# A change to a kernel

A Trainium2 kernel in raw Bass. Each change is traced through the code before it is run; then its result is given, and at the end why.

## The inputs

From the reference program:

~~~python
kernel_name = 'mk_conv_attn_hybrid_d2_conv_nchw512_r4_4c7895'
~~~

The reference program's inputs, by name, type and shape:

~~~text
x: float32 [4, 128, 16, 16]
L0_conv_wq: float32 [16, 128]
L0_conv_bq: float32 [16]
L0_conv_wk: float32 [16, 128]
L0_conv_bk: float32 [16]
L0_conv_wv: float32 [128, 128]
L0_conv_bv: float32 [128]
L0_conv_gamma: float32 [1]
L1_attn_Wk: float32 [128, 128]
L1_attn_Wq: float32 [128, 128]
L1_attn_Wv: float32 [128, 128]
L1_ffn_gate_w: float32 [8, 128]
L1_ffn_w1: float32 [8, 512, 128]
L1_ffn_b1: float32 [8, 512]
L1_ffn_w2: float32 [8, 128, 512]
L1_ffn_b2: float32 [8, 128]
~~~

## The kernel

This version passes the check below. Parts that the changes do not touch are left out, as marked.

~~~python
import numpy as np
import concourse.bass as bass
from concourse import mybir
from concourse.alu_op_type import AluOpType as ALU
from contextlib import ExitStack
B, C, H, W = 4, 128, 16, 16
TOK = H * W
T = B * TOK
HALF = T // 2
NHALF = T // HALF
C8 = C // 8
QK = 2 * C8
HEADS, DK = 8, 16
E, HID = 8, 512
MT = HID // 128
K2N = 2
K8 = W // K2N
WQ, W4 = 4, 4
TILES = HALF // 128
EPS = 1e-5
GR, HR = 4, 4
BIG = 1e38
RSQRT_MAGIC = float(0x5F3759DF - (1 << 22))
ID0, AVG0, CEN0, ONE0, ROW0, INDEX0, CONSTS = 0, 128, 256, 384, 448, 449, 457
def hybrid_program(nc, x_in, convw, convb, bv, gamma, attw, gate, w1, w2, b1, b2, consts, out):
    f32, f32r, i32 = mybir.dt.float32, mybir.dt.float32r, mybir.dt.int32
    ACT = mybir.ActivationFunctionType
    AX = mybir.AxisListType
    comb_rows_dram = nc.dram_tensor("comb_rows", (NHALF, E, HALF), f32, kind="Internal").ap()
    with ExitStack() as ctx:
        def sb(name, shape, dt=f32):
            return ctx.enter_context(nc.sbuf_tensor(name, shape, dt))
        def sem(name):
            return ctx.enter_context(nc.semaphore(name))
        cst = sb("cst", [128, CONSTS])
        ident, avg, cen = cst[:, ID0:ID0 + 128], cst[:, AVG0:AVG0 + 128], cst[:, CEN0:CEN0 + 128]
# ... lines 37 to 48 left out
        w1h = [sb(f"w1h{e}", [128, HID], f32r) for e in range(E)]
# ... lines 50 to 55 left out
        dev = sb("dev", [128, T])
# ... lines 57 to 60 left out
        G = room[:, 4096:4096 + GR * HALF].rearrange("p (g t) -> p g t", g=GR)
        part = room[:, 6144:7168].rearrange("p (s t) -> p s t", s=2)
        A = room[:, 0:2048].rearrange("p (k w v) -> p w k v", k=K8, w=W)
        S = room[:, 2048:4096].rearrange("p (q w k v) -> p q w k v", q=WQ, w=W4, k=K8)
        vT = room[:, 4096:5120].rearrange("p (k c) -> p k c", c=C)
        cq = room[0:32 + C8, 5120:7168].rearrange("p (b w h k) -> p b w h k", b=B, w=W, h=H)
        ck = room[0:32 + C8, 7168:7680].rearrange("p (b n) -> p b n", b=B)
        nv, ny, na = (sb(n, [128, TILES]) for n in ("nv", "ny", "na"))
        cmax = sb("cmax", [128, WQ, W4 * K8])
        csum = sb("csum", [128, WQ, W4, K8])
        crcp = sb("crcp", [128, WQ, W4, K8])
        kT = [sb(f"kT{g}", [128, T]) for g in range(2)]
        qT = [sb(f"qT{g}", [128, T]) for g in range(2)]
        vpad = sb("vpad", [128, T // 128, HEADS, 32])
        nmx = sb("nmx", [128, 2, T // 128, 128])
        probs = sb("probs", [128, 2, 4, 2, TOK])
# ... lines 77 to 82 left out
        g_gap, g_exp, g_sum, g_rcp = (sb(n, [128, TILES]) for n in ("g_gap", "g_exp", "g_sum", "g_rcp"))
# ... lines 84 to 86 left out
        x2l = sb("x2l", [128, T], f32r)
        PS = ctx.enter_context(nc.psum_tensor("PS", [128, 8, 512], f32))
        x_in_s = [sem(f"x_in{p}") for p in range(NHALF)]
        convb_in, bv_in, czero, tzero = sem("convb_in"), sem("bv_in"), sem("czero"), sem("tzero")
        convw_in, attw_in, cst_in = sem("convw_in"), sem("attw_in"), sem("cst_in")
        w1_in, w2_in = [sem(f"w1_in{e}") for e in range(E)], [sem(f"w2_in{s}") for s in range(2)]
        w1h_ready, w1l_ready = sem("w1h_ready"), sem("w1l_ready")
        proj_done, cq_ready, ck_ready = sem("proj_done"), sem("cq_ready"), sem("ck_ready")
        vT_done, vT_ready, energy_done = sem("vT_done"), sem("vT_ready"), sem("energy_done")
        cmax_ready, shifted, exp_ready = sem("cmax_ready"), sem("shifted"), sem("exp_ready")
# ... lines 97 to 99 left out
        centered, dev_ready, sq_ready = sem("centered"), sem("dev_ready"), sem("sq_ready")
        var_done, spread_done, rstd_ready, xn_ready = sem("var_done"), sem("spread_done"), sem("rstd_ready"), sem("xn_ready")
        qkv_done, act_kq_ready, dve_kq_ready = sem("qkv_done"), sem("act_kq_ready"), sem("dve_kq_ready")
        v_done, v_ready, vzero = sem("v_done"), sem("v_ready"), sem("vzero")
        raw_done, max_ready = sem("raw_done"), sem("max_ready")
        nmT_done, nmT_ready = sem("nmT_done"), sem("nmT_ready")
        score_done, prob_ready, paired, pv_done = sem("score_done"), sem("prob_ready"), sem("paired"), sem("pv_done")
        rcp_ready, att_ready, t2_ready = sem("rcp_ready"), sem("att_ready"), sem("t2_ready")
        logits_done, x2h_ready, x2l_ready = sem("logits_done"), sem("x2h_ready"), sem("x2l_ready")
        gstep, gap_ready, gexp_ready, comb_ready = sem("gstep"), sem("gap_ready"), sem("gexp_ready"), sem("comb_ready")
# ... lines 110 to 115 left out
        def cols(p):
            return slice(p * HALF, (p + 1) * HALF)
        RAW_BANKS = [(4, 5), (6, 7)]
        SCORE_HEADS = [[(0, 1), (2, 3)], [(0, 1, 2), (3,)]]
        SCORE_BANKS = [[(0, 1), (2, 3)], [(4, 5, 6), (4,)]]
        PV_BANK = [6, 7, 7, 7]
        NMT_BANK = [2, 4]
        VISITS = NHALF * E
        LAG = 3
        STEPS = MT * VISITS
        WEIGH_LAG = 8
        GATING_LAG = [0, 1]
        CEN_BANK = [0, 1, 4, 4]
        VAR_BANK = [2, 3, 5, 5]
        KQ_BANK = [(4, 5, 6, 7), (0, 1, 2, 3)]
        V_BANK = [0, 6]
        U_BANK, Y_BANK, GATE_BANK = (0, 1), (2, 3), (3, 4)
        GATING = [0, 32]
        RAW0, RAW_STEPS, SCORES, UNIT_STEPS, ATTEND_LAST, NORM = 1, 8, 10, 4, 25, 26
        G_LOGITS, G_ORDER, G_EXP, G_WEIGHTS, G_ROWS = 0, 1, 2, 2, 4
        COMB_AFTER = [3, 11]
        LAST_UNIT = 7
        def raw_slot(n):
            r = n - RAW0
            return (TILES + r // 2, r % 2) if 0 <= r < RAW_STEPS else None
        def scores_unit(n):
            u, rest = divmod(n - SCORES, UNIT_STEPS)
            return 4 + u if rest == 0 and 0 <= u < 4 else None
        def attend_unit(n):
            return LAST_UNIT if n == ATTEND_LAST else scores_unit(n - UNIT_STEPS) if n < ATTEND_LAST else None
        def weigh_visit(n):
            for k in range(VISITS):
                if n == MT * k + WEIGH_LAG + (GATING_LAG[k // E] if k % E == 0 else 0):
                    return k
            return None
        @block.sync
        def _(sp):
            for p in range(NHALF):
                sp.dma_start(x_sb[:, cols(p)], x_in[:, cols(p)]).then_inc(x_in_s[p], 16)
            sp.dma_start(cst[:, :], consts).then_inc(cst_in, 16)
            sp.dma_start(attw_sb[:, :], attw).then_inc(attw_in, 16)
            for e in range(2):
                sp.dma_start(w1raw[e][:, :], w1[:, e * HID:(e + 1) * HID]).then_inc(w1_in[e], 16)
            sp.dma_start(gate_sb[:, :], gate).then_inc(cst_in, 16)
            sp.dma_start(b2_sb[:, :], b2).then_inc(cst_in, 16)
            sp.dma_start(b1_sb[:, :], b1).then_inc(cst_in, 16)
            def comb_everywhere(p, part):
                if part == 0:
                    sp.wait_ge(combT_ready, p + 1)
                    sp.dma_start(comb_rows_dram[p], combT[:, cols(p)]).then_inc(comb_out, 16)
                    sp.wait_ge(comb_out, 16 * (p + 1))
                for e in range(E)[part * E // 2:(part + 1) * E // 2]:
                    if p:
                        sp.wait_ge(part_ready, e + 1)
                    sp.dma_start(combB[:, e, :], comb_rows_dram[p, e, :].partition_broadcast(128))\
                        .then_inc(combB_in[e], 16)
            for e in range(2, E):
                sp.dma_start(w1raw[e][:, :], w1[:, e * HID:(e + 1) * HID]).then_inc(w1_in[e], 16)
            for n in range(2):
                half = slice(n * E // 2, (n + 1) * E // 2)
                sp.dma_start(w2_sb[:, half, :], w2[:, half, :]).then_inc(w2_in[n], 16)
            for p in range(NHALF):
                comb_everywhere(p, 0)
                comb_everywhere(p, 1)
            for p in range(NHALF):
                sp.wait_ge(acc_done, E * (p + 1))
                sp.dma_start(out[:, cols(p)], t2[:, cols(p)]).then_inc(out_sent, 16)
            sp.wait_ge(out_sent, 16 * NHALF)
        @block.gpsimd
        def _(pool):
            nc.gpsimd.memset(room[0:32 + C8, 5120:7680], 0.0).then_inc(czero, 1)
            nc.gpsimd.memset(vpad[:, :, :, :], 0.0).then_inc(vzero, 1)
            nc.gpsimd.memset(nmx[:, :, :, :], 0.0).then_inc(vzero, 1)
            for q in range(WQ):
                pool.wait_ge(crcp_ready, q + 1)
                a = A[:, q * W4:(q + 1) * W4, :, :]
                nc.gpsimd.tensor_tensor(a, a, crcp[:, q].unsqueeze(3).broadcast_to([128, W4, K8, W]), ALU.mult)\
                    .then_inc(A_ready, 1)
            def low_weights(e):
                pool.wait_ge(w1h_ready, e + 1)
                nc.gpsimd.tensor_tensor(w1l[e][:, :], w1raw[e][:, :], w1h[e][:, :].bitcast(f32), ALU.subtract)\
                    .then_inc(w1l_ready, 1)
            def pair(u, s):
                heads = SCORE_HEADS[u // 4][s]
                pool.wait_ge(prob_ready, 2 * u + s + 1)
                if u >= 2:
                    pool.wait_ge(pv_done, u - 1)
                j = slice(heads[0], heads[-1] + 1)
                nc.gpsimd.tensor_tensor(pairs[:, u % 2, j, :], probs[:, u % 2, j, 0, :], probs[:, u % 2, j, 1, :],
                                        ALU.add).then_inc(paired, 1)
            def accumulate(k, s, p):
                pool.wait_ge(part_ready, k + 1)
                if not (isinstance(k, int) and k == 0):
                    pool.wait_ge(acc_done, k)
                nc.gpsimd.tensor_tensor(t2[:, cols(p)], t2[:, cols(p)], part[:, s, :], ALU.add).then_inc(acc_done, 1)
            pool.wait_ge(rstd_ready, 2)
            for e in range(E):
                low_weights(e)
            for u in range(4):
                for s in range(2):
                    pair(u, s)
            for n in range(STEPS):
                if scores_unit(n):
                    for s in range(2):
                        pair(scores_unit(n), s)
                if n >= WEIGH_LAG and n % MT == 0:
                    k = (n - WEIGH_LAG) // MT
                    accumulate(k, k % 2, k // E)
            for k in range(VISITS - WEIGH_LAG // MT, VISITS):
                accumulate(k, k % 2, 1)
        @block.scalar
        def _(act):
            act.dma_start(convw_sb[:, :], convw).then_inc(convw_in, 16)
            act.dma_start(convb_sb[:, :], convb).then_inc(convb_in, 16)
            act.dma_start(bv_sb[:, :], bv.partition_broadcast(128)).then_inc(bv_in, 16)
            act.dma_start(gamma_sb[:, :], gamma.partition_broadcast(128)).then_inc(bv_in, 16)
            act.wait_ge(tzero, 1)
            nc.scalar.activation(table[0:1, 0:1], table[0:1, 0:1], ACT.Exp).then_inc(table_loaded, 1)
            act.wait_ge(convb_in, 16)
            act.wait_ge(czero, 1)
            for p in range(NHALF):
                act.wait_ge(proj_done, p + 1)
                pair = slice(2 * p, 2 * p + 2)
                nc.scalar.activation(cq[0:C8, pair, :, :, 0].rearrange("c b w h -> c (b w h)"), PS[64:64 + C8, p, :],
# ... lines 240 to 242 left out
            def conv_exp(q):
                act.wait_ge(shifted, q + 1)
                nc.scalar.activation(A[:, q * W4:(q + 1) * W4, :, :], S[:, q], ACT.Exp).then_inc(exp_ready, 1)
            def load_table(function):
                nc.scalar.activation(table[0:1, 0:1], cst[0:1, 0:1], function).then_inc(table_loaded, 1)
            def norm_square(n):
                act.wait_ge(centered, n + 1)
                nc.scalar.activation(sq[:, cols(n % 2)], PS[:, CEN_BANK[n], :], ACT.Square).then_inc(sq_ready, 1)
            def high_weights(e):
                act.wait_ge(w1_in[e], 16)
                nc.scalar.activation(w1h[e][:, :], w1raw[e][:, :], ACT.Copy).then_inc(w1h_ready, 1)
            def heads_out(p, n):
                g = n // 2
                act.wait_ge(qkv_done, 4 * p + n + 1)
                src = PS[:, KQ_BANK[p][n], :]
                if n % 2 == 0:
                    nc.scalar.activation(kT[g][:, cols(p)], src, ACT.Copy).then_inc(act_kq_ready, 1)
                else:
                    nc.scalar.activation(qT[g][:, cols(p)], src, ACT.Identity, bias=row16).then_inc(act_kq_ready, 1)
            def values_out(p):
                act.wait_ge(v_done, p + 1)
                act.wait_ge(vzero, 2)
                dst = vpad[:, TILES * p:TILES * (p + 1), :, :].rearrange("p t h c -> p (t h c)")\
                    .rearrange("p (th r) -> p th r", r=64)
                src = PS[:, V_BANK[p], :].rearrange("p (th r) -> p th r", r=32)
                for par in range(2):
                    nc.scalar.activation(dst[:, :, 48 * par:48 * par + DK], src[:, :, DK * par:DK * (par + 1)], ACT.Copy)\
                        .then_inc(v_ready, 1)
            def exps(u, s):
                p = u // 4
                heads, banks = SCORE_HEADS[p][s], SCORE_BANKS[p][s]
                act.wait_ge(score_done, 2 * u + s + 1)
                if u >= 2:
                    act.wait_ge(pv_done, u - 1)
                nc.scalar.activation(probs[:, u % 2, heads[0]:heads[-1] + 1, :, :].rearrange("p a b c -> p (a b c)"),
                                     PS[:, banks[0]:banks[-1] + 1, :].rearrange("p a b -> p (a b)"), ACT.Exp,
                                     scale=DK ** -0.5).then_inc(prob_ready, 1)
            def gate_exp(p):
                act.wait_ge(gap_ready, p + 1)
                nc.scalar.activation(g_exp[:, :], g_gap[:, :], ACT.Exp).then_inc(gexp_ready, 1)
            def gelu(n):
                c = MT * (n // MT % E) + n % MT
                act.wait_ge(up_done, n + 1)
                if n >= GR:
                    act.wait_ge(down_done, n - GR + 1)
                nc.scalar.activation(G[:, n % GR, :], PS[:, U_BANK[n % 2], :], ACT.Gelu, bias=b1_sb[:, c:c + 1])\
                    .then_inc(gelu_done, 1)
# ... lines 290 to 298 left out
            norm_square(1)
            act.wait_ge(cst_in, 64)
            for n in range(2):
                heads_out(0, n)
            values_out(0)
            for u in range(4):
                for s in range(2):
                    exps(u, s)
            for n in range(3):
                heads_out(1, n)
            norm_square(2)
            heads_out(1, 3)
            values_out(1)
            load_table(ACT.Gelu)
            for n in range(STEPS):
                if scores_unit(n):
                    for s in range(2):
                        exps(scores_unit(n), s)
                gelu(n)
                if n == NORM:
                    norm_square(3)
                for p in range(NHALF):
                    g = n - GATING[p]
                    if g == G_EXP:
                        gate_exp(p)
        @block.vector
        def _(dve):
            nc.vector.memset(table[0:1, 0:1], 0.0).then_inc(tzero, 1)
            dve.wait_ge(convb_in, 16)
            dve.wait_ge(czero, 1)
            for p in range(NHALF):
                dve.wait_ge(proj_done, p + 1)
                pair = slice(2 * p, 2 * p + 2)
                nc.vector.tensor_scalar(cq[32:32 + C8, pair, :, :, 1].rearrange("c b w h -> c (b w h)"),
                                        PS[96:96 + C8, p, :], convb_sb[96:96 + C8, 0:1], None, ALU.add).then_inc(cq_ready, 1)
                nc.vector.tensor_scalar(ck[0:C8, pair, :], PS[0:C8, p, 0:TOK].rearrange("c (b n) -> c b n", b=2),
                                        convb_sb[0:C8, 0:1], None, ALU.add).then_inc(ck_ready, 1)
            def values(i):
                dve.wait_ge(vT_done, i + 1)
                nc.vector.tensor_tensor(vT[:, 4 * i:4 * i + 4, :],
                                        PS[:, 4 + i, :].rearrange("p (a c) -> p a c", c=C),
                                        bv_sb[:, :].unsqueeze(1).broadcast_to([128, 4, C]), ALU.add).then_inc(vT_ready, 1)
            def shift(q):
                e = PS[:, q, :].rearrange("p (g v) -> p g v", v=W)
# ... lines 343 to 366 left out
            def conv_add(p):
                dve.wait_ge(conv_done, 2 * (p + 1))
                if p == 0:
                    for q in range(NHALF):
                        dve.wait_ge(x_in_s[q], 16)
                nc.vector.scalar_tensor_tensor(
                    t1[:, cols(p)].rearrange("p (b n) -> p b n", b=2), PS[:, 4 + 2 * p:6 + 2 * p, 0:TOK],
                    gamma_sb[:, 0:1], x_sb[:, cols(p)].rearrange("p (b n) -> p b n", b=2),
                    ALU.mult, ALU.add).then_inc(t1_ready, 1)
            steps = [0]
            def then(ins):
                steps[0] += 1
                ins.then_inc(gstep, 1)
                dve.wait_ge(gstep, steps[0])
            def norm_dev(n):
                dve.wait_ge(sq_ready, n + 1)
                nc.vector.tensor_copy(dev[:, cols(n % 2)], PS[:, CEN_BANK[n], :]).then_inc(dev_ready, 1)
            def norm_rstd(n):
                dve.wait_ge(var_done, n + 1)
                then(nc.vector.tensor_scalar(nv[:, :], PS[:, VAR_BANK[n], 0:TILES], 0.5, 0.5 * EPS, ALU.mult, ALU.add))
                then(nc.vector.tensor_scalar(ny[:, :].bitcast(i32), nv[:, :].bitcast(i32), -0.5, RSQRT_MAGIC,
                                             ALU.mult, ALU.add))
                for k in range(3):
                    then(nc.vector.tensor_tensor(na[:, :], ny[:, :], ny[:, :], ALU.mult))
                    then(nc.vector.scalar_tensor_tensor(na[:, :], na[:, :], -1.0, nv[:, :], ALU.mult, ALU.mult))
                    last = nc.vector.scalar_tensor_tensor(ny[:, :], na[:, :], 1.5, ny[:, :], ALU.add, ALU.mult)
                    if k < 2:
                        then(last)
                last.then_inc(rstd_ready, 1)
            def norm_out(n):
                dve.wait_ge(spread_done, n + 1)
                nc.vector.tensor_tensor(xn[:, cols(n % 2)], dev[:, cols(n % 2)], PS[:, VAR_BANK[n], :],
                                        ALU.mult).then_inc(xn_ready, 1)
            def heads_out(n):
                g = n // 2
                dve.wait_ge(qkv_done, n + 1)
                src = PS[:, KQ_BANK[0][n], :]
                if n % 2 == 0:
                    nc.vector.tensor_copy(kT[g][:, cols(0)], src).then_inc(dve_kq_ready, 1)
                else:
                    nc.vector.tensor_scalar(qT[g][:, cols(0)], src, row16, None, ALU.add).then_inc(dve_kq_ready, 1)
            def raw_max(t, s):
                dve.wait_ge(raw_done, 2 * t + s + 1)
                if t < TILES:
                    banks = RAW_BANKS[s]
                    src = PS[:, banks[0]:banks[1] + 1, :].rearrange("p b (g m) -> p b g m", g=2)
                    dst = nmx[:, :, t, :].rearrange("p g (j c) -> p j g c", c=32)[:, 2 * s:2 * s + 2, :, DK]
                else:
                    src = PS[:, 4:8, 0:TOK]
                    dst = nmx[:, s, t, :].rearrange("p (j c) -> p j c", c=32)[:, :, DK]
                nc.vector.tensor_reduce(dst, src, AX.X, ALU.max, negate=True).then_inc(max_ready, 1)
            def image_max_rows(b):
                tok = slice(b * TOK, (b + 1) * TOK)
                for g in range(2):
                    dve.wait_ge(nmT_done, 2 * b + g + 1)
                    nc.vector.tensor_tensor(kT[g][:, tok], kT[g][:, tok], PS[:, NMT_BANK[b] + g, 0:TOK], ALU.add)\
                        .then_inc(nmT_ready, 1)
            def max_rows():
                for g in range(2):
                    dve.wait_ge(nmT_done, 4 + g + 1)
                    nc.vector.tensor_tensor(kT[g][:, cols(1)], kT[g][:, cols(1)], PS[:, 4 + g, :], ALU.add)\
                        .then_inc(nmT_ready, 1)
            def attend(b):
                tok = slice(b * TOK, (b + 1) * TOK)
                dve.wait_ge(pv_done, 2 * (b + 1))
                nc.vector.reciprocal(att[:, b % 2, :], PS[:, PV_BANK[b], TOK:2 * TOK]).then_inc(rcp_ready, 1)
                dve.wait_ge(rcp_ready, b + 1)
                nc.vector.tensor_tensor(att[:, b % 2, :], PS[:, PV_BANK[b], 0:TOK], att[:, b % 2, :], ALU.mult)\
                    .then_inc(att_ready, 1)
                dve.wait_ge(att_ready, b + 1)
                nc.vector.tensor_tensor(t2[:, tok], t1[:, tok], att[:, b % 2, :], ALU.add).then_inc(t2_ready, 1)
            def split_x2(p):
                dve.wait_ge(xn_ready, NHALF + p + 1)
                nc.vector.tensor_copy(x2h[:, cols(p)], xn[:, cols(p)]).then_inc(x2h_ready, 1)
                dve.wait_ge(x2h_ready, p + 1)
                nc.vector.tensor_tensor(x2l[:, cols(p)], xn[:, cols(p)], x2h[:, cols(p)].bitcast(f32), ALU.subtract)\
                    .then_inc(x2l_ready, 1)
            def spread(v):
                return v.unsqueeze(2).broadcast_to([128, TILES, E])
            def top_logits(p):
                dve.wait_ge(logits_done, p + 1)
                for t in range(TILES):
                    last = nc.vector.max(g_top[:, t, :], PS[:, GATE_BANK[p], t * E:(t + 1) * E])
                then(last)
            def top_experts(p):
# ... lines 452 to 454 left out
                nc.vector.tensor_tensor(g_gap[:, :], g_top[:, :, 1], g_top[:, :, 0], ALU.subtract)\
                    .then_inc(gap_ready, 1)
                for k, onehot in enumerate((g_oh1, g_oh2)):
                    nc.vector.tensor_tensor(onehot[:, :, :], index.unsqueeze(1).broadcast_to([128, TILES, E]),
                                            spread(g_at[:, :, k]), ALU.is_equal).then_inc(onehot_ready, 1)
            def top_weights(p):
                dve.wait_ge(gexp_ready, p + 1)
                dve.wait_ge(onehot_ready, 2 * (p + 1))
                nc.vector.tensor_scalar(g_sum[:, :], g_exp[:, :], 1.0, None, ALU.add).then_inc(gsum_ready, 1)
                then(nc.vector.tensor_tensor(g_oh2[:, :, :], g_oh2[:, :, :], spread(g_exp[:, :]), ALU.mult))
                dve.wait_ge(gsum_ready, p + 1)
# ... lines 466 to 470 left out
            def comb_rows(p):
                dve.wait_ge(combT_done, p + 1)
                nc.vector.tensor_copy(combT[:, cols(p)], PS[0:E, GATE_BANK[p], :]).then_inc(combT_ready, 1)
            def weigh(k):
# ... lines 475 to 478 left out
                nc.vector.scalar_tensor_tensor(part[:, k % 2, :], PS[:, Y_BANK[k % 2], :], b2_sb[:, k % E:k % E + 1],
                                               combB[:, k % E, :], ALU.add, ALU.mult).then_inc(part_ready, 1)
            conv_add(0)
            conv_add(1)
            norm_dev(0)
            norm_rstd(0)
            norm_out(0)
            norm_dev(1)
            norm_rstd(1)
            for n in range(2, 4):
                heads_out(n)
            dve.wait_ge(vzero, 2)
            raw_max(0, 0)
            raw_max(0, 1)
            raw_max(1, 0)
            norm_out(1)
            raw_max(1, 1)
            raw_max(2, 0)
            image_max_rows(0)
            raw_max(2, 1)
            raw_max(3, 0)
            raw_max(3, 1)
            image_max_rows(1)
            attend(0)
            attend(1)
            norm_dev(2)
            norm_rstd(2)
            norm_out(2)
            split_x2(0)
            for n in range(STEPS):
                if raw_slot(n):
                    raw_max(*raw_slot(n))
                if n == RAW0 + RAW_STEPS:
                    max_rows()
                if attend_unit(n - 1) in (5, 7):
                    attend(attend_unit(n - 1) // 2)
                if n == NORM:
                    norm_dev(3)
                if n == NORM + 2:
                    norm_rstd(3)
                if n == NORM + 3:
                    norm_out(3)
                    split_x2(1)
                k = weigh_visit(n)
# ... lines 523 to 537 left out
        def _(pe):
# ... lines 539 to 551 left out
            def energy(q):
                if q == 0:
                    pe.wait_ge(cq_ready, 2 * NHALF)
                    pe.wait_ge(ck_ready, 2 * NHALF)
                for w in range(W4):
                    for b in range(B):
# ... lines 558 to 562 left out
            def conv_values(i):
                for k in range(4 * i, 4 * i + 4):
                    last = mm(PS[:, 4 + i, (k % 4) * C:(k % 4 + 1) * C], x_k[:, k, :], convw_sb[:, QK:QK + C],
                              start=True, stop=True)
                last.then_inc(vT_done, 1)
# ... lines 568 to 578 left out
            def norm_center(n):
                p = n % 2
                pe.wait_ge((t1_ready, t2_ready)[n // 2], 2 * (p + 1) if n // 2 else p + 1)
                mm(PS[:, CEN_BANK[n], :], cen, (t1, t2)[n // 2][:, cols(p)], start=True, stop=True)\
                    .then_inc(centered, 1)
            def norm_var(n):
                pe.wait_ge(sq_ready, n + 1)
                for t in range(TILES):
                    last = mm(PS[:, VAR_BANK[n], t:t + 1],
                              sq[:, n % 2 * HALF + t * 128:n % 2 * HALF + (t + 1) * 128], avg[:, 0:1],
                              start=True, stop=True)
                last.then_inc(var_done, 1)
            def norm_spread(n):
                pe.wait_ge(rstd_ready, n + 1)
                for t in range(TILES):
                    last = nc.tensor.transpose(PS[:, VAR_BANK[n], t * 128:(t + 1) * 128],
                                               ny[:, t:t + 1].broadcast_to([128, 128]), ident)
                last.then_inc(spread_done, 1)
            def project(p, n):
                if n == 0:
                    pe.wait_ge(xn_ready, p + 1)
                w = 2 * (n % 2) + n // 2
                mm(PS[:, KQ_BANK[p][n], :], attw_sb[:, w * 128:(w + 1) * 128], xn[:, cols(p)], start=True, stop=True)\
                    .then_inc(qkv_done, 1)
            def project_v(p):
                for t in range(TILES):
                    last = mm(PS[:, V_BANK[p], t * 128:(t + 1) * 128],
                              xn[:, p * HALF + t * 128:p * HALF + (t + 1) * 128],
                              attw_sb[:, 512:640], start=True, stop=True)
                last.then_inc(v_done, 1)
            def head_rows(j):
                return slice(32 * j, 32 * j + 32)
            def raw_scores(t, s):
                if t == 0:
                    pe.wait_ge(act_kq_ready, 2)
                    pe.wait_ge(dve_kq_ready, 2)
                if t:
                    pe.wait_ge(max_ready, 2 * t + s - 1)
                b = t // 2
                for g in range(2):
                    for a, bank in enumerate(RAW_BANKS[s]):
                        rows = head_rows(2 * s + a)
                        last = mm(PS[:, bank, g * TOK:(g + 1) * TOK], kT[g][rows, t * 128:(t + 1) * 128],
                                  qT[g][rows, b * TOK:(b + 1) * TOK], start=True, stop=True)
                last.then_inc(raw_done, 1)
            def raw_heads(t, g):
                if t == TILES and g == 0:
                    pe.wait_ge(v_ready, 2 * NHALF)
                else:
                    pe.wait_ge(max_ready, 2 * t + g)
                b = t // 2
                for j in range(4):
                    last = mm(PS[:, 4 + j, 0:TOK], kT[g][head_rows(j), t * 128:(t + 1) * 128],
                              qT[g][head_rows(j), b * TOK:(b + 1) * TOK], start=True, stop=True)
                last.then_inc(raw_done, 1)
            def image_max_transpose(b):
                pe.wait_ge(max_ready, 4 * (b + 1))
                if b == 0:
                    pe.wait_ge(xn_ready, 2)
                for g in range(2):
                    for t in range(2):
                        last = nc.tensor.transpose(PS[:, NMT_BANK[b] + g, t * 128:(t + 1) * 128],
                                                   nmx[:, g, 2 * b + t, :], ident)
                    last.then_inc(nmT_done, 1)
            def max_transpose():
                pe.wait_ge(max_ready, 4 * TILES)
                for g in range(2):
                    for t in range(TILES):
                        last = nc.tensor.transpose(PS[:, 4 + g, t * 128:(t + 1) * 128], nmx[:, g, TILES + t, :], ident)
                    last.then_inc(nmT_done, 1)
            def scores(u, s):
                b, g, p = u // 2, u % 2, u // 4
                if u == 0:
                    pe.wait_ge(v_ready, 2)
                pe.wait_ge(nmT_ready, 6 if p else 2 * (b + 1))
                if p:
                    pe.wait_ge(prob_ready, 2 * u + s)
                elif u:
                    pe.wait_ge(prob_ready, 2 * u + s - 1)
                tok = slice(b * TOK, (b + 1) * TOK)
                for mt in range(2):
                    m = slice(b * TOK + mt * 128, b * TOK + (mt + 1) * 128)
                    for j, bank in zip(SCORE_HEADS[p][s], SCORE_BANKS[p][s]):
                        last = mm(PS[:, bank, mt * TOK:(mt + 1) * TOK], qT[g][head_rows(j), m], kT[g][head_rows(j), tok],
                                  start=True, stop=True)
                last.then_inc(score_done, 1)
            def attend(u, sums):
                b, g, p = u // 2, u % 2, u // 4
                if not sums:
                    pe.wait_ge(prob_ready, 2 * u + 2)
                    if g == 0 and b >= 1 and PV_BANK[b] == PV_BANK[b - 1]:
                        pe.wait_ge(t2_ready, b)
                    for mt in range(2):
                        for j in range(4):
                            mm(PS[head_rows(j), PV_BANK[b], 0:TOK], vpad[:, 2 * b + mt, 2 * j + g, :],
                               probs[:, u % 2, j, mt, :], start=(g == 0 and mt == 0), stop=(g == 1 and mt == 1),
                               skip_group_check=True)
                else:
                    pe.wait_ge(paired, 2 * u + 2)
                    for j in range(4):
                        last = mm(PS[head_rows(j), PV_BANK[b], TOK:2 * TOK], ones_par[:, g, :],
                                  pairs[:, u % 2, j, :], start=False, stop=(g == 1), skip_group_check=True)
                    last.then_inc(pv_done, 1)
            def logits(p):
                pe.wait_ge(xn_ready, NHALF + p + 1)
                for t in range(TILES):
                    last = mm(PS[:, GATE_BANK[p], t * E:(t + 1) * E], xn[:, p * HALF + t * 128:p * HALF + (t + 1) * 128],
                              gate_sb[:, :], start=True, stop=True)
                last.then_inc(logits_done, 1)
# ... lines 688 to 692 left out
            def up(n):
                e, p, m = n // MT % E, n // (MT * E), n % MT
                if m == 0 and p == 0:
                    pe.wait_ge(w1l_ready, e + 1)
                if n >= 2:
                    pe.wait_ge(gelu_done, n - 1)
                if n % (MT * E) == 0:
                    pe.wait_ge(x2h_ready, p + 1)
                if n == 0:
                    pe.wait_ge(act_kq_ready, 6)
                o, ms = PS[:, U_BANK[n % 2], :], slice(m * 128, (m + 1) * 128)
                mm(o, w1h[e][:, ms], x2h[:, cols(p)], start=True, stop=False)
                mm(o, w1l[e][:, ms], x2h[:, cols(p)], start=False, stop=False)
                if n % (MT * E) == 0:
                    pe.wait_ge(x2l_ready, p + 1)
                mm(o, w1h[e][:, ms], x2l[:, cols(p)], start=False, stop=True).then_inc(up_done, 1)
            def down(n):
                k, m = n // MT, n % MT
                e = k % E
                if m == 0:
                    if k in (0, E // 2):
                        pe.wait_ge(w2_in[k // (E // 2)], 16)
                    if k >= 2:
                        pe.wait_ge(part_ready, k - 1)
                    if k == 1:
                        pe.wait_ge(combT_ready, 1)
                pe.wait_ge(gelu_done, n + 1)
                mm(PS[:, Y_BANK[k % 2], :], w2_sb[:, e, m * 128:(m + 1) * 128], G[:, n % GR, :],
                   start=(m == 0), stop=(m == MT - 1)).then_inc(down_done, 1)
# ... lines 722 to 729 left out
            norm_center(1)
            norm_var(0)
            norm_var(1)
            norm_spread(0)
            pe.wait_ge(attw_in, 16)
            for n in range(4):
                project(0, n)
            project_v(0)
            raw_scores(0, 0)
            raw_scores(0, 1)
            norm_spread(1)
            for t in (1, 2):
                for s in range(2):
                    raw_scores(t, s)
            image_max_transpose(0)
            scores(0, 0)
            raw_scores(3, 0)
            scores(0, 1)
            raw_scores(3, 1)
# ... lines 749 to 759 left out
            for u in (2, 3):
                attend(u, 0)
                attend(u, 1)
            for n in range(3):
                project(1, n)
            norm_center(2)
            project(1, 3)
            norm_var(2)
            project_v(1)
            norm_spread(2)
            for n in range(STEPS):
                if raw_slot(n):
                    raw_heads(*raw_slot(n))
                if n == RAW0 + RAW_STEPS:
                    max_transpose()
                if scores_unit(n):
                    scores(scores_unit(n), 0)
                up(n)
                if scores_unit(n):
                    scores(scores_unit(n), 1)
                for p in range(NHALF):
                    g = n - GATING[p]
                    if g == G_LOGITS:
                        logits(p)
# ... lines 784 to 786 left out
                    norm_center(3)
                if n >= LAG:
                    down(n - LAG)
                if attend_unit(n):
                    attend(attend_unit(n), 0)
                    attend(attend_unit(n), 1)
                if n == NORM + 1:
                    norm_var(3)
                if n == NORM + 2:
                    norm_spread(3)
            for n in range(STEPS - LAG, STEPS):
                down(n)
def kernel(**inputs):
# ... lines 800 to 802 left out
    def by_parity(w):
        w = w.reshape(C, HEADS // 2, 2, DK).transpose(0, 2, 1, 3)
        return np.pad(w, ((0, 0), (0, 0), (0, 0), (0, 32 - DK))).reshape(C, 256)
# ... lines 806 to 830 left out
    args = [nc.dram_tensor(k, v.shape, mybir.dt.from_np(v.dtype), kind="ExternalInput").ap()
            for k, v in arrays.items()]
    out = nc.dram_tensor("out", (C, T), mybir.dt.float32, kind="ExternalOutput").ap()
# ... lines 834 to 837 left out
~~~

## The check

Each version is built for the chip and then run in the instruction-level simulator with its race detector on. The run must end, and the outputs must be finite and agree with the reference within bounds. A version can fail by a data race, a semaphore race, a deadlock, NaN or inf, wrong values, a read of memory that it has not written, or a refusal by the build. The simulator fills memory that was never written with NaN and refuses most reads of bytes that still belong to an earlier tile.

## Change 1, to the kernel above

~~~diff
--- before.py
+++ after.py
@@ -20,10 +20,9 @@
 EPS = 1e-5
 GR, HR = 4, 4
 BIG = 1e38
-RSQRT_MAGIC = float(0x5F3759DF - (1 << 22))
 ID0, AVG0, CEN0, ONE0, ROW0, INDEX0, CONSTS = 0, 128, 256, 384, 448, 449, 457
 def hybrid_program(nc, x_in, convw, convb, bv, gamma, attw, gate, w1, w2, b1, b2, consts, out):
-    f32, f32r, i32 = mybir.dt.float32, mybir.dt.float32r, mybir.dt.int32
+    f32, f32r = mybir.dt.float32, mybir.dt.float32r
     ACT = mybir.ActivationFunctionType
     AX = mybir.AxisListType
     comb_rows_dram = nc.dram_tensor("comb_rows", (NHALF, E, HALF), f32, kind="Internal").ap()
@@ -65,7 +64,8 @@
         vT = room[:, 4096:5120].rearrange("p (k c) -> p k c", c=C)
         cq = room[0:32 + C8, 5120:7168].rearrange("p (b w h k) -> p b w h k", b=B, w=W, h=H)
         ck = room[0:32 + C8, 7168:7680].rearrange("p (b n) -> p b n", b=B)
-        nv, ny, na = (sb(n, [128, TILES]) for n in ("nv", "ny", "na"))
+        nv, ny = (sb(n, [128, 2, TILES]) for n in ("nv", "ny"))
+        half_power, euler = (sb(n, [128, TILES]) for n in ("half_power", "euler"))
         cmax = sb("cmax", [128, WQ, W4 * K8])
         csum = sb("csum", [128, WQ, W4, K8])
         crcp = sb("crcp", [128, WQ, W4, K8])
@@ -87,6 +87,7 @@
         x2l = sb("x2l", [128, T], f32r)
         PS = ctx.enter_context(nc.psum_tensor("PS", [128, 8, 512], f32))
         x_in_s = [sem(f"x_in{p}") for p in range(NHALF)]
+        nv_ready, powers = sem("nv_ready"), sem("powers")
         convb_in, bv_in, czero, tzero = sem("convb_in"), sem("bv_in"), sem("czero"), sem("tzero")
         convw_in, attw_in, cst_in = sem("convw_in"), sem("attw_in"), sem("cst_in")
         w1_in, w2_in = [sem(f"w1_in{e}") for e in range(E)], [sem(f"w2_in{s}") for s in range(2)]
@@ -116,9 +117,8 @@
         def cols(p):
             return slice(p * HALF, (p + 1) * HALF)
         RAW_BANKS = [(4, 5), (6, 7)]
-        SCORE_HEADS = [[(0, 1), (2, 3)], [(0, 1, 2), (3,)]]
-        SCORE_BANKS = [[(0, 1), (2, 3)], [(4, 5, 6), (4,)]]
-        PV_BANK = [6, 7, 7, 7]
+        SCORE_BANKS = [[(0, 1), (2, 3)], [(4, 5), (6, 7)]]
+        PV_BANK = [6, 7, 4, 4]
         NMT_BANK = [2, 4]
         VISITS = NHALF * E
         LAG = 3
@@ -127,22 +127,18 @@
         GATING_LAG = [0, 1]
         CEN_BANK = [0, 1, 4, 4]
         VAR_BANK = [2, 3, 5, 5]
-        KQ_BANK = [(4, 5, 6, 7), (0, 1, 2, 3)]
+        KQ_BANK = [(4, 5, 6, 7), (1, 2, 3, 0)]
         V_BANK = [0, 6]
+        WARM_BANK = [7, 3]
         U_BANK, Y_BANK, GATE_BANK = (0, 1), (2, 3), (3, 4)
         GATING = [0, 32]
-        RAW0, RAW_STEPS, SCORES, UNIT_STEPS, ATTEND_LAST, NORM = 1, 8, 10, 4, 25, 26
+        RAW0, RAW_STEPS, NORM = 1, 8, 26
+        SCORES, ATTENDS = {10: 4, 13: 5, 18: 6, 21: 7}, {15: 2, 23: 3}
         G_LOGITS, G_ORDER, G_EXP, G_WEIGHTS, G_ROWS = 0, 1, 2, 2, 4
         COMB_AFTER = [3, 11]
-        LAST_UNIT = 7
         def raw_slot(n):
             r = n - RAW0
             return (TILES + r // 2, r % 2) if 0 <= r < RAW_STEPS else None
-        def scores_unit(n):
-            u, rest = divmod(n - SCORES, UNIT_STEPS)
-            return 4 + u if rest == 0 and 0 <= u < 4 else None
-        def attend_unit(n):
-            return LAST_UNIT if n == ATTEND_LAST else scores_unit(n - UNIT_STEPS) if n < ATTEND_LAST else None
         def weigh_visit(n):
             for k in range(VISITS):
                 if n == MT * k + WEIGH_LAG + (GATING_LAG[k // E] if k % E == 0 else 0):
@@ -184,6 +180,8 @@
         @block.gpsimd
         def _(pool):
             nc.gpsimd.memset(room[0:32 + C8, 5120:7680], 0.0).then_inc(czero, 1)
+            nc.gpsimd.memset(half_power[:, :], -0.5)
+            nc.gpsimd.memset(euler[:, :], float(np.exp(1.0))).then_inc(powers, 1)
             nc.gpsimd.memset(vpad[:, :, :, :], 0.0).then_inc(vzero, 1)
             nc.gpsimd.memset(nmx[:, :, :, :], 0.0).then_inc(vzero, 1)
             for q in range(WQ):
@@ -196,11 +194,10 @@
                 nc.gpsimd.tensor_tensor(w1l[e][:, :], w1raw[e][:, :], w1h[e][:, :].bitcast(f32), ALU.subtract)\
                     .then_inc(w1l_ready, 1)
             def pair(u, s):
-                heads = SCORE_HEADS[u // 4][s]
+                j = slice(2 * s, 2 * s + 2)
                 pool.wait_ge(prob_ready, 2 * u + s + 1)
                 if u >= 2:
                     pool.wait_ge(pv_done, u - 1)
-                j = slice(heads[0], heads[-1] + 1)
                 nc.gpsimd.tensor_tensor(pairs[:, u % 2, j, :], probs[:, u % 2, j, 0, :], probs[:, u % 2, j, 1, :],
                                         ALU.add).then_inc(paired, 1)
             def accumulate(k, s, p):
@@ -208,16 +205,33 @@
                 if not (isinstance(k, int) and k == 0):
                     pool.wait_ge(acc_done, k)
                 nc.gpsimd.tensor_tensor(t2[:, cols(p)], t2[:, cols(p)], part[:, s, :], ALU.add).then_inc(acc_done, 1)
-            pool.wait_ge(rstd_ready, 2)
+            def rstd(n):
+                pool.wait_ge(nv_ready, n + 1)
+                if n >= 2:
+                    pool.wait_ge(spread_done, n - 1)
+                nc.gpsimd.tensor_tensor(ny[:, n % 2, :], nv[:, n % 2, :], half_power[:, :], ALU.pow)\
+                    .then_inc(rstd_ready, 1)
+            def gate_exp(p):
+                pool.wait_ge(gap_ready, p + 1)
+                nc.gpsimd.tensor_tensor(g_exp[:, :], euler[:, :], g_gap[:, :], ALU.pow).then_inc(gexp_ready, 1)
+            pool.wait_ge(powers, 1)
+            rstd(0)
+            rstd(1)
             for e in range(E):
                 low_weights(e)
             for u in range(4):
                 for s in range(2):
                     pair(u, s)
+            rstd(2)
             for n in range(STEPS):
-                if scores_unit(n):
+                for p in range(NHALF):
+                    if n == GATING[p] + G_EXP:
+                        gate_exp(p)
+                if n == NORM + 2:
+                    rstd(3)
+                if n in SCORES:
                     for s in range(2):
-                        pair(scores_unit(n), s)
+                        pair(SCORES[n], s)
                 if n >= WEIGH_LAG and n % MT == 0:
                     k = (n - WEIGH_LAG) // MT
                     accumulate(k, k % 2, k // E)
@@ -270,16 +284,13 @@
                         .then_inc(v_ready, 1)
             def exps(u, s):
                 p = u // 4
-                heads, banks = SCORE_HEADS[p][s], SCORE_BANKS[p][s]
+                banks = SCORE_BANKS[p][s]
                 act.wait_ge(score_done, 2 * u + s + 1)
                 if u >= 2:
                     act.wait_ge(pv_done, u - 1)
-                nc.scalar.activation(probs[:, u % 2, heads[0]:heads[-1] + 1, :, :].rearrange("p a b c -> p (a b c)"),
+                nc.scalar.activation(probs[:, u % 2, 2 * s:2 * s + 2, :, :].rearrange("p a b c -> p (a b c)"),
                                      PS[:, banks[0]:banks[-1] + 1, :].rearrange("p a b -> p (a b)"), ACT.Exp,
                                      scale=DK ** -0.5).then_inc(prob_ready, 1)
-            def gate_exp(p):
-                act.wait_ge(gap_ready, p + 1)
-                nc.scalar.activation(g_exp[:, :], g_gap[:, :], ACT.Exp).then_inc(gexp_ready, 1)
             def gelu(n):
                 c = MT * (n // MT % E) + n % MT
                 act.wait_ge(up_done, n + 1)
@@ -301,26 +312,21 @@
             for n in range(2):
                 heads_out(0, n)
             values_out(0)
+            for n in range(4):
+                heads_out(1, n)
             for u in range(4):
                 for s in range(2):
                     exps(u, s)
-            for n in range(3):
-                heads_out(1, n)
+            values_out(1)
             norm_square(2)
-            heads_out(1, 3)
-            values_out(1)
             load_table(ACT.Gelu)
             for n in range(STEPS):
-                if scores_unit(n):
+                if n in SCORES:
                     for s in range(2):
-                        exps(scores_unit(n), s)
+                        exps(SCORES[n], s)
                 gelu(n)
                 if n == NORM:
                     norm_square(3)
-                for p in range(NHALF):
-                    g = n - GATING[p]
-                    if g == G_EXP:
-                        gate_exp(p)
         @block.vector
         def _(dve):
             nc.vector.memset(table[0:1, 0:1], 0.0).then_inc(tzero, 1)
@@ -381,18 +387,10 @@
             def norm_dev(n):
                 dve.wait_ge(sq_ready, n + 1)
                 nc.vector.tensor_copy(dev[:, cols(n % 2)], PS[:, CEN_BANK[n], :]).then_inc(dev_ready, 1)
-            def norm_rstd(n):
+            def norm_variance(n):
                 dve.wait_ge(var_done, n + 1)
-                then(nc.vector.tensor_scalar(nv[:, :], PS[:, VAR_BANK[n], 0:TILES], 0.5, 0.5 * EPS, ALU.mult, ALU.add))
-                then(nc.vector.tensor_scalar(ny[:, :].bitcast(i32), nv[:, :].bitcast(i32), -0.5, RSQRT_MAGIC,
-                                             ALU.mult, ALU.add))
-                for k in range(3):
-                    then(nc.vector.tensor_tensor(na[:, :], ny[:, :], ny[:, :], ALU.mult))
-                    then(nc.vector.scalar_tensor_tensor(na[:, :], na[:, :], -1.0, nv[:, :], ALU.mult, ALU.mult))
-                    last = nc.vector.scalar_tensor_tensor(ny[:, :], na[:, :], 1.5, ny[:, :], ALU.add, ALU.mult)
-                    if k < 2:
-                        then(last)
-                last.then_inc(rstd_ready, 1)
+                nc.vector.tensor_scalar(nv[:, n % 2, :], PS[:, VAR_BANK[n], 0:TILES], EPS, None, ALU.add)\
+                    .then_inc(nv_ready, 1)
             def norm_out(n):
                 dve.wait_ge(spread_done, n + 1)
                 nc.vector.tensor_tensor(xn[:, cols(n % 2)], dev[:, cols(n % 2)], PS[:, VAR_BANK[n], :],
@@ -481,18 +479,17 @@
             conv_add(0)
             conv_add(1)
             norm_dev(0)
-            norm_rstd(0)
+            norm_variance(0)
+            norm_variance(1)
+            norm_dev(1)
             norm_out(0)
-            norm_dev(1)
-            norm_rstd(1)
+            norm_out(1)
             for n in range(2, 4):
                 heads_out(n)
             dve.wait_ge(vzero, 2)
-            raw_max(0, 0)
-            raw_max(0, 1)
-            raw_max(1, 0)
-            norm_out(1)
-            raw_max(1, 1)
+            for t in range(2):
+                for s in range(2):
+                    raw_max(t, s)
             raw_max(2, 0)
             image_max_rows(0)
             raw_max(2, 1)
@@ -502,7 +499,7 @@
             attend(0)
             attend(1)
             norm_dev(2)
-            norm_rstd(2)
+            norm_variance(2)
             norm_out(2)
             split_x2(0)
             for n in range(STEPS):
@@ -510,12 +507,12 @@
                     raw_max(*raw_slot(n))
                 if n == RAW0 + RAW_STEPS:
                     max_rows()
-                if attend_unit(n - 1) in (5, 7):
-                    attend(attend_unit(n - 1) // 2)
+                if n in ATTENDS:
+                    attend(ATTENDS[n])
                 if n == NORM:
                     norm_dev(3)
                 if n == NORM + 2:
-                    norm_rstd(3)
+                    norm_variance(3)
                 if n == NORM + 3:
                     norm_out(3)
                     split_x2(1)
@@ -592,15 +589,23 @@
                 pe.wait_ge(rstd_ready, n + 1)
                 for t in range(TILES):
                     last = nc.tensor.transpose(PS[:, VAR_BANK[n], t * 128:(t + 1) * 128],
-                                               ny[:, t:t + 1].broadcast_to([128, 128]), ident)
+                                               ny[:, n % 2, t:t + 1].broadcast_to([128, 128]), ident)
                 last.then_inc(spread_done, 1)
             def project(p, n):
                 if n == 0:
                     pe.wait_ge(xn_ready, p + 1)
+                if p and n == 3:
+                    pe.wait_ge(v_ready, 2)
                 w = 2 * (n % 2) + n // 2
                 mm(PS[:, KQ_BANK[p][n], :], attw_sb[:, w * 128:(w + 1) * 128], xn[:, cols(p)], start=True, stop=True)\
                     .then_inc(qkv_done, 1)
+            def warm(stage, count):
+                pe.wait_ge(w1h_ready, 1)
+                for _ in range(count):
+                    mm(PS[:, WARM_BANK[stage], :], w1h[0][:, 0:128], w1h[0][:, :], start=True, stop=True)
             def project_v(p):
+                if p:
+                    pe.wait_ge(t2_ready, 1)
                 for t in range(TILES):
                     last = mm(PS[:, V_BANK[p], t * 128:(t + 1) * 128],
                               xn[:, p * HALF + t * 128:p * HALF + (t + 1) * 128],
@@ -634,7 +639,7 @@
             def image_max_transpose(b):
                 pe.wait_ge(max_ready, 4 * (b + 1))
                 if b == 0:
-                    pe.wait_ge(xn_ready, 2)
+                    pe.wait_ge(act_kq_ready, 6)
                 for g in range(2):
                     for t in range(2):
                         last = nc.tensor.transpose(PS[:, NMT_BANK[b] + g, t * 128:(t + 1) * 128],
@@ -647,21 +652,34 @@
                         last = nc.tensor.transpose(PS[:, 4 + g, t * 128:(t + 1) * 128], nmx[:, g, TILES + t, :], ident)
                     last.then_inc(nmT_done, 1)
             def scores(u, s):
-                b, g, p = u // 2, u % 2, u // 4
+                b, g = u // 2, u % 2
                 if u == 0:
                     pe.wait_ge(v_ready, 2)
-                pe.wait_ge(nmT_ready, 6 if p else 2 * (b + 1))
-                if p:
-                    pe.wait_ge(prob_ready, 2 * u + s)
-                elif u:
+                pe.wait_ge(nmT_ready, 2 * (b + 1))
+                if u:
                     pe.wait_ge(prob_ready, 2 * u + s - 1)
                 tok = slice(b * TOK, (b + 1) * TOK)
                 for mt in range(2):
                     m = slice(b * TOK + mt * 128, b * TOK + (mt + 1) * 128)
-                    for j, bank in zip(SCORE_HEADS[p][s], SCORE_BANKS[p][s]):
-                        last = mm(PS[:, bank, mt * TOK:(mt + 1) * TOK], qT[g][head_rows(j), m], kT[g][head_rows(j), tok],
+                    for a, bank in enumerate(SCORE_BANKS[0][s]):
+                        rows = head_rows(2 * s + a)
+                        last = mm(PS[:, bank, mt * TOK:(mt + 1) * TOK], qT[g][rows, m], kT[g][rows, tok],
                                   start=True, stop=True)
                 last.then_inc(score_done, 1)
+            def scores_of_four(u):
+                b, g = u // 2, u % 2
+                pe.wait_ge(nmT_ready, 6)
+                pe.wait_ge(prob_ready, 2 * u)
+                if u == 6:
+                    pe.wait_ge(t2_ready, 3)
+                tok = slice(b * TOK, (b + 1) * TOK)
+                for mt in range(2):
+                    m = slice(b * TOK + mt * 128, b * TOK + (mt + 1) * 128)
+                    for j in range(4):
+                        last = mm(PS[:, 4 + j, mt * TOK:(mt + 1) * TOK], qT[g][head_rows(j), m],
+                                  kT[g][head_rows(j), tok], start=True, stop=True)
+                        if mt and j % 2:
+                            last.then_inc(score_done, 1)
             def attend(u, sums):
                 b, g, p = u // 2, u % 2, u // 4
                 if not sums:
@@ -730,17 +748,19 @@
             norm_center(1)
             norm_var(0)
             norm_var(1)
+            warm(0, 2)
             norm_spread(0)
+            norm_spread(1)
+            warm(0, 2)
             pe.wait_ge(attw_in, 16)
             for n in range(4):
                 project(0, n)
             project_v(0)
             raw_scores(0, 0)
-            raw_scores(0, 1)
-            norm_spread(1)
-            for t in (1, 2):
-                for s in range(2):
-                    raw_scores(t, s)
+            for n, (t, s) in enumerate(((0, 1), (1, 0), (1, 1), (2, 0))):
+                raw_scores(t, s)
+                project(1, n)
+            raw_scores(2, 1)
             image_max_transpose(0)
             scores(0, 0)
             raw_scores(3, 0)
@@ -760,23 +780,22 @@
             for u in (2, 3):
                 attend(u, 0)
                 attend(u, 1)
-            for n in range(3):
-                project(1, n)
+            project_v(1)
+            warm(1, 6)
             norm_center(2)
-            project(1, 3)
+            warm(1, 3)
             norm_var(2)
-            project_v(1)
+            warm(1, 5)
             norm_spread(2)
+            warm(1, 4)
             for n in range(STEPS):
                 if raw_slot(n):
                     raw_heads(*raw_slot(n))
                 if n == RAW0 + RAW_STEPS:
                     max_transpose()
-                if scores_unit(n):
-                    scores(scores_unit(n), 0)
+                if n in SCORES:
+                    scores_of_four(SCORES[n])
                 up(n)
-                if scores_unit(n):
-                    scores(scores_unit(n), 1)
                 for p in range(NHALF):
                     g = n - GATING[p]
                     if g == G_LOGITS:
@@ -787,9 +806,10 @@
                     norm_center(3)
                 if n >= LAG:
                     down(n - LAG)
-                if attend_unit(n):
-                    attend(attend_unit(n), 0)
-                    attend(attend_unit(n), 1)
+                if n in ATTENDS:
+                    for u in (2 * ATTENDS[n], 2 * ATTENDS[n] + 1):
+                        attend(u, 0)
+                        attend(u, 1)
                 if n == NORM + 1:
                     norm_var(3)
                 if n == NORM + 2:
~~~

### Trace

1. Hunks in order.
- Constants and types: `RSQRT_MAGIC` and `i32` go.
- SBUF: `nv`, `ny` become [128, 2, TILES]; `na` goes; `half_power` and `euler` arrive.
- Semaphores: `nv_ready`, `powers`.
- Banks and schedule: second-half scores use banks 4-7, `PV_BANK` is [6,7,4,4], `KQ_BANK[1]` is (1,2,3,0), `WARM_BANK` is [7,3]. `SCORES` and `ATTENDS` become dicts.
- gpsimd: two memsets, `rstd` and `gate_exp` by `ALU.pow`, new loop placement.
- scalar: `heads_out(1, n)` moves before the exps; `values_out(1)` precedes `norm_square(2)`; `gate_exp` leaves.
- vector: `norm_rstd` becomes `norm_variance`; the order of dev, variance and out changes for n = 0, 1.
- tensor: waits in `project`, `project_v` and `image_max_transpose`; `warm`; `scores_of_four`; reordered main list.

2. New constants. Pool writes `half_power`, then `euler` with `.then_inc(powers, 1)`, and executes `pool.wait_ge(powers, 1)` before `rstd(0)`. The increment sits on the later memset, so both writes precede the pow reads. All operands of the pow instructions are fp32 SBUF, so the rule that GpSimd has no PSUM access is kept. `nv` comes from PSUM through VectorE. Closed.

3. `nv` and `ny` reuse. `norm_variance(0)` fills slot 0 and (1) fills slot 1; n = 2 and 3 reuse them. `norm_variance(2)` follows `norm_out(0)`, whose wait on `spread_done` follows pool's read of `nv` slot 0. Pool's rewrite of `ny` waits `spread_done` at n-1, giving 1 for n = 2 and 2 for n = 3. Closed.

4. First normalisation on the tensor queue: `norm_center(1)`, `norm_var(0)`, `norm_var(1)`, `warm(0, 2)`, `norm_spread(0)`, `norm_spread(1)`. Bank 7 is last read by `conv_add(1)`, and `norm_center(1)` waits `t1_ready` 2, so the warm matmuls are safe. Their result is never read: `project(0, 3)` overwrites bank 7 with start=True. `w1h[0]` is gated by `w1h_ready` 1; the scalar lines that call `high_weights` are left out.

5. Does banks 2/3 spreading race with the variance read? `norm_spread(n)` waits `rstd_ready` n+1, behind `nv_ready` n+1, behind the variance read. Closed.

6. The vector order is now `norm_dev(0)`, `norm_variance(0)`, `norm_variance(1)`, `norm_dev(1)`, `norm_out(0)`, `norm_out(1)`. Is the `dev` write ordered before its read?
For half 0: `norm_dev(0)` precedes `norm_variance(0)`, which raises `nv_ready` to 1. Pool raises `rstd_ready` to 1, PE raises `spread_done` to 1, and `norm_out(0)` waits on it. The chain starts after the dev copy, so it is ordered.
For half 1: `norm_dev(1)` writes `dev[:, cols(1)]` and increments `dev_ready`. `norm_out(1)` reads `dev[:, cols(1)]` after `dve.wait_ge(spread_done, n + 1)`, that is 2. `spread_done` 2 needs `rstd_ready` 2, which needs `nv_ready` 2, incremented by `norm_variance(1)`. That instruction stands in front of `norm_dev(1)`, so the chain does not contain the copy.

7. Could another wait cover it? Printed `norm_out`, `norm_spread` and `rstd` never wait on `dev_ready`. Between the copy and its reader there is only `norm_out(0)`, waiting for `spread_done` 1, also older than the copy. Neither `warm` nor the PE order adds a dependency on the copy. Before the change, `norm_rstd(1)` with its `then` waits on `gstep` stood between `norm_dev(1)` and `norm_out(1)`; the removed block took those waits away.
The Trainium skill's VectorE page says the DRAIN is not a visibility fence and that a same-engine read-after-write needs a semaphore. It also reports that one intervening VectorE op removed the staleness on silicon. `norm_out(0)` intervenes, so values may well be right, but no semaphore orders the pair. The kernel's other same-engine reads wait explicitly, as in `dve.wait_ge(rcp_ready, b + 1)` and `dve.wait_ge(x2h_ready, p + 1)`. The finding is an unordered read-after-write on `dev[:, 512:1024]`.

8. Projections for half 1. `project(1, 0)` waits `xn_ready` 2, behind both norm outs, so banks 1, 2 and 3 are free. `project(1, 3)` targets bank 0, used by `project_v(0)`, and waits `v_ready` 2, both of the `values_out(0)` reads. `image_max_transpose(0)` waits `act_kq_ready` 6 = 2 + 4, so banks 0-3 are drained before transposes and scores. Scalar queue: `values_out(0)` precedes `heads_out(1, 3)`, so there is no cycle.

9. `project_v(1)` writes bank 6 after `t2_ready` 1, behind the read of `PV_BANK[0]`. `warm(1, ...)` writes bank 3 after `attend(3, 0)` waited `prob_ready` 8. `norm_center(2)` waits `t2_ready` 2. Closed.

10. Second-half attention. At n = 10, `scores_of_four(4)` waits `nmT_ready` 6 and `prob_ready` 8; at n = 13, unit 5 waits 10. At n = 15 `attend(4, 0)` writes bank 4, waiting only `prob_ready` 10, while exps(5) reads bank 4. Is it protected? `up(15)` precedes it and waits `gelu_done` 14; gelu(13) follows both exps(5) on the strict-FIFO scalar queue. Closed. At n = 18 unit 6 waits `t2_ready` 3, from vector's attend(2) at n = 15. At n = 23, `up(23)` waits `gelu_done` 22, after exps(7). Closed.

11. Pool placement. `gate_exp(0)` at n = 2 needs `gap_ready` 1, and `gate_exp(1)` at n = 34 needs 2. `rstd(3)` at n = 28 needs `nv_ready` 4, which vector produces at its n = 28 after PE's `norm_var(3)` at n = 27. No cycle shows in the printed lines; parts of `weigh` and `top_experts` are left out.

12. Forecast: banks, counts and queue order close, and the values are probably right. The one open pair is `norm_dev(1)` writing and `norm_out(1)` reading `dev[:, cols(1)]` on VectorE with no wait containing the write. It is present on every schedule, so the race detector should report it first. The remaining doubt is whether the detector accepts the intervening `norm_out(0)` as order.

Verdict before the run: it fails with a data race (chance of passing: 24 in 100).

### Result

The version failed with a data race.

~~~text
RaceCondition: Single-core race (core 0)
READ(dev) without proper synchronization with prior op WRITE(dev) which is DVE instruction #29, but this READ is only synchronized with DVE instructions through #28.
Prior Instruction I-605 : DVE TensorCopy wait:S[sq_ready]>=2 out=[dt.float32@dev_set+512:[[1024, 128], [1, 512]]] in=[dt.float32@PS_set+512:[[4096, 128], [1, 512]]]  update:S[dev_ready]++1
Current Instruction I-609 : DVE TensorTensor wait:S[spread_done]>=2 out=[dt.float32@xn_set+512:[[1024, 128], [1, 512]]] in=[dt.float32@dev_set+512:[[1024, 128], [1, 512]], dt.float32@PS_set+1536:[[4096, 128], [1, 512]]] op=AluOpType.mult  update:S[xn_ready]++1
~~~

## Trying a fix

Step 6 found this fault, and step 7 the missing wait. I-605 is `norm_dev(1)`, DVE #29, writing `dev_set+512`; I-609 is `norm_out(1)`, whose `spread_done` 2 reaches only #28, `norm_variance(1)`. A `dev_ready` wait at 2 supplies the order and keeps the variance before the copy.

~~~diff
--- before.py
+++ after.py
@@ -484,4 +484,5 @@
             norm_dev(1)
             norm_out(0)
+            dve.wait_ge(dev_ready, 2)
             norm_out(1)
             for n in range(2, 4):
~~~

Calls 0 and 1 of `norm_dev` raise `dev_ready` to 2, and the third copy stands after the new wait, so the count contains the write of I-605. The copy needs only `sq_ready` 2, which `norm_var(1)` already needed, so no cycle arises. Calls 0, 2 and 3 copy before their variance and stay ordered. The remaining risk is a fault in the later bank schedule or the pow values that this race hid; the printed waits there close. Chance of passing: 82 in 100.

The patched version passed the check.

The run confirms that a wait on `dev_ready` at 2 ends the report and that the check finds no second fault behind it; the patched version was not run on a chip. The patch cures the fault: the reader now waits for the copy itself. It undoes no line of the change. It gives up only the freedom of `norm_out(1)` to start before the copy has completed. `norm_dev(1)` placed in front of `norm_variance(1)` is another place to mend, untested.

## Why change 1 failed

The rule, from the message and the Trainium skill's VectorE page, is that queue position alone does not make a same-engine read-after-write safe. The checker asks for a wait that contains the write. In the passing kernel `norm_rstd(1)` followed `norm_dev(1)`, and its `gstep` waits and its `rstd_ready` increment covered the copy. In the page's trn2 measurements one intervening VectorE instruction also removed the staleness, and `norm_out(0)` intervenes here. So the pair may well read right values on a chip without the wait, but it was not run on one.

The trace in hindsight. The forecast was right. Step 6 decided it by showing that the chain behind `spread_done` 2 starts before the copy.

Step 7 has one overstatement: "The kernel's other same-engine reads wait explicitly". `norm_out(0)` reads `dev` with no wait on `dev_ready`; only the `spread_done` chain orders it.

Steps 4 and 11 rested partly on left-out lines and said so. The result settles the doubt in step 12: the checker does not count the intervening `norm_out(0)` as order. The patched version keeps the banks and counts of steps 8 to 10, which the simulator accepted.

To carry over. When same-engine instructions are reordered or a block of self-waits is removed, trace each reader's wait back to the instruction that starts its chain and check that the writer does not come after it on the queue.
